# A change to a kernel

A Trainium2 kernel in raw Bass. Each change is traced through the code before it is run; then its result is given, and at the end why.

## The inputs

From the reference program:

~~~python
kernel_name = 'mk_sandwich_d1_jaxref_r8_7156fe'
_drawn_inputs = setup_inputs
def setup_inputs(seed: int=0):
    np.random.seed(seed)
    _w = jnp.asarray
    def _L0_attn_setup():
        import jax, jax.numpy as jnp
        import numpy as np
        N_EMBD = 128
        N_HEAD = 16
        HEAD_SIZE = 64
        LN_EPS = 0.001
        key = jax.random.key(seed)
        ks = jax.random.split(key, 7)
        B, S, D, H, E = (4, 256, N_EMBD, N_HEAD, HEAD_SIZE)
        x = jax.random.normal(ks[0], (B, S, D), dtype=jnp.float32)
        scale = 1.0 / np.sqrt(D)
        Wq = jax.random.normal(ks[1], (H, D, E), dtype=jnp.float32) * scale
        Wk = jax.random.normal(ks[2], (H, D, E), dtype=jnp.float32) * scale
        Wv = jax.random.normal(ks[3], (H, D, E), dtype=jnp.float32) * scale
        Wo = jax.random.normal(ks[4], (H * E, D), dtype=jnp.float32) * scale
        gamma = jnp.ones((D,), dtype=jnp.float32)
        beta = jnp.zeros((D,), dtype=jnp.float32)
        return {'x': x, 'Wq': Wq, 'Wk': Wk, 'Wv': Wv, 'Wo': Wo, 'gamma': gamma, 'beta': beta}
    _L0_attn_in = _L0_attn_setup()
    def _L0_ffn_setup():
        import jax, jax.numpy as jnp
        import numpy as np
        S, B, H, F, E, K = (256, 4, 128, 512, 8, 2)
        key = jax.random.key(seed)
        k1, k2, k3, k4 = jax.random.split(key, 4)
        scale_h = 1.0 / np.sqrt(H)
        scale_f = 1.0 / np.sqrt(F)
        return {'x': jax.random.normal(k1, (S, B, H), dtype=jnp.float32), 'router_w': jax.random.normal(k2, (H, E), dtype=jnp.float32) * scale_h, 'w1': jax.random.normal(k3, (E, H, F), dtype=jnp.float32) * scale_h, 'w2': jax.random.normal(k4, (E, F, H), dtype=jnp.float32) * scale_f}
    _L0_ffn_in = _L0_ffn_setup()
    _d = {'L0_attn_x': _L0_attn_in['x'], 'L0_attn_Wq': _L0_attn_in['Wq'], 'L0_attn_Wk': _L0_attn_in['Wk'], 'L0_attn_Wv': _L0_attn_in['Wv'], 'L0_attn_Wo': _L0_attn_in['Wo'], 'L0_attn_gamma': _L0_attn_in['gamma'], 'L0_attn_beta': _L0_attn_in['beta'], 'L0_ffn_router_w': _L0_ffn_in['router_w'], 'L0_ffn_w1': _L0_ffn_in['w1'], 'L0_ffn_w2': _L0_ffn_in['w2']}
    _x0 = _d['L0_attn_x']
    _d['L0_attn_x'] = jax.random.normal(jax.random.fold_in(jax.random.key(seed), 1), (16, 256, 128), dtype=_x0.dtype)
    del _x0
    return _d
def setup_inputs(seed=0):
    import zlib
    import numpy as np
    out = dict(_drawn_inputs(seed))
    spreads = {'L0_attn_gamma': (1.0, 0.2), 'L0_attn_beta': (0.0, 0.1)}
    factors = {}
    for name, (base, spread) in spreads.items():
        noise = np.random.default_rng([zlib.crc32(name.encode()), seed]).standard_normal(out[name].shape)
        drawn = base * np.exp(spread * noise) if base else spread * noise
        out[name] = jnp.asarray(drawn.astype(out[name].dtype))
    for name, factor in factors.items():
        out[name] = (out[name] * factor).astype(out[name].dtype)
    return out
~~~

## The kernel

This version passes the check below. Parts that the changes do not touch are left out, as marked.

~~~python
from contextlib import ExitStack
import concourse.bass as bass
from concourse import mybir
ALU = mybir.AluOpType
ACT = mybir.ActivationFunctionType
F32 = mybir.dt.float32
F32R = mybir.dt.float32r
BF16 = mybir.dt.bfloat16
U32 = mybir.dt.uint32
I32 = mybir.dt.int32
AX_X = mybir.AxisListType.X
P = 128
# ... lines 13 to 15 left out
def sandwich_kernel(nc, x, wq, wk, wv, wo, gamma, beta, router_w, w1, w2, out):
    B, S, D = x.shape
    H, _, E = wq.shape
    NE, _, F = w1.shape
    T = S // P
    NP = H // 2
# ... lines 22 to 35 left out
    REC = D + 4
    C_ID, C_GATE = D, D + 1
    UNUSED = TILES - K * N // ROWS
    assert (D, E, T, NP, F) == (P, P // 2, 2, 8, 512) and NT % GT == 0
    x_tiles = x.rearrange("b (p t) d -> b p t d", p=P)
    sent = nc.dram_tensor("sent_rows", ((NE + 1) * CAP, REC), F32, kind="Internal").ap()
    back = nc.dram_tensor("expert_rows", (K * N + (NE + UNUSED) * ROWS, D), F32, kind="Internal").ap()
    back_groups = back[0:K * N, :].rearrange("(r g b p t) d -> r g p b t d", r=K, g=NG, p=P, t=T)
    out_groups = out.rearrange("(g b) (p t) d -> g p b t d", g=NG, p=P)
    with ExitStack() as ctx:
# ... lines 46 to 50 left out
        def sem(name):
            if name not in sems:
                sems[name] = ctx.enter_context(nc.semaphore(name))
            return sems[name]
# ... lines 55 to 60 left out
        wo_sb = sb("wo_sb", [P, NP, D])
# ... lines 62 to 64 left out
        w2_sb = sb("w2_sb", [P, NE, NF, D])
        rw_sb = sb("rw_sb", [P, NE])
        gamma_t = sb("gamma_t", [P, T, D])
        beta_t = sb("beta_t", [P, T, D])
# ... lines 69 to 74 left out
        x_in = sb("x_in", [P, T, D])
        x_res = sb("x_res", [P, T, D])
        xn = sb("xn", [P, T, D])
        xn_res = sb("xn_res", [P, T, D])
# ... lines 79 to 89 left out
        hT = sb("hT", [P, 2, S])
        shift = sb("shift", [P, 2, GT])
        x1 = sb("x1", [P, NT, D])
        att = sb("att", [P, T, D])
        z1 = sb("z1", [P, T, D])
        z2 = sb("z2", [P, T, D])
        z3 = sb("z3", [P, T, D])
# ... lines 97 to 100 left out
        xf = sb("xf", [P, T, D])
        rec = [sb(f"rec{r}", [P, T, REC]) for r in range(K)]
        xfT = sb("xfT", [P, S])
# ... lines 104 to 114 left out
        before = sb("before", [P, 2 * T * NE])
# ... lines 116 to 123 left out
        earlier = sb("earlier", [P, P], BF16)
# ... lines 125 to 145 left out
        got = sb("got", [P, RING, 2, REC])
        gT = wv_hi[:].rearrange("p (s i r) -> p s i r", s=2, i=2)
        w1_e = wqk_hi[:].rearrange("p i c -> p (i c)").rearrange("p (s i f) -> p s i f", s=2, i=2)
        hidT = sb("hidT", [P, 2, NF, ROWS])
        yo = v_sb[:].rearrange("p t c -> p (t c)")[:, 0:RING * ROWS].rearrange("p (k t d) -> p k t d", k=RING, t=2)
        zz = w1_in[:].rearrange("p e f -> p (e f)").rearrange("p (s r k d) -> p s r k d", s=4, r=K, k=GT)
        zn = hidT[:, 0].rearrange("p c r -> p (c r)").rearrange("p (s k d) -> p s k d", s=2, k=GT)
        y_out = sb("y_out", [P, 2, GT, D])
        SC = [ctx.enter_context(nc.psum_tensor(f"SC{n}", [P, 2, 512], F32)) for n in range(2)]
        PT0, PT1O, M, A = (bank(n) for n in ("PT0", "PT1O", "M", "A"))
        O = PT1O[:, S:2 * S]
        LATE_Q, EARLY_Q = slice(0, S), slice(S, S + P)
        qk_mm, qk_sb = sem("qk_mm"), sem("qk_sb")
        s_mm = sem("s_mm")
        mx = sem("mx")
        exp_done = sem("exp_done")
        rc, nrm = sem("rc"), sem("nrm")
        t0_mm, t1_mm = sem("t0_mm"), sem("t1_mm")
        pt0_sb, pt1_sb = sem("pt0_sb"), sem("pt1_sb")
        pv_mm, o_sb = sem("pv_mm"), sem("o_sb")
        got_ld = [sem(f"got_ld{k}") for k in range(RING)]
        back_st = [sem(f"back_st{k}") for k in range(RING)]
        zz_ld = [sem(f"zz_ld{k}") for k in range(4)]
        out_st = [sem(f"out_st{k}") for k in range(2)]
        v_mm, v_done = sem("v_mm"), sem("v_done")
        wq_ld = [sem(f"wq_ld{g}") for g in range(2)]
        wk_ld = [sem(f"wk_ld{g}") for g in range(2)]
        w1_in_f, w1_hi_f, w1_lo_f = (w[:].rearrange("p e f -> p (e f)") for w in (w1_in, w1_hi, w1_lo))
        W1_BATCHES = 2
        W1_SLICE = NE * F // (NP * W1_BATCHES)
        block = ctx.enter_context(nc.Block())
        out_bank, rows_bank = A[:, 0:2 * D], PT0[:, 0:ROWS]
# ... lines 178 to 183 stand in the diff
                for b in range(B + LAG):
                    body(b)
            return run
        def half_cols(g):
            return slice(g * H * E // 2, (g + 1) * H * E // 2)
        def there(b, back=0):
            return not isinstance(b, int) or 0 <= b - back < B
        STEPS = NP // 2
        def v_turn(b, u):
            if u == STEPS - 1:
                return (0, 0, 4 * b + 5) if there(b, -1) else None
            return ((1, 0, 4 * b + 2), (0, 1, 4 * b + 3), (1, 1, 4 * b + 4))[u]
        def is_last(b):
            return isinstance(b, int) and b == B - 1
        def at(b, n, size):
            return slice(b * n, b * n + size) if isinstance(b, int) else bass.ds(b * n, size)
        @block.sync
        def _(sp):
            sp.dma_start(x_in[:], x_tiles[0]).then_inc(sem("x_in_ld"), 16)
            def load_qk(g):
                hs = slice(8 * g, 8 * g + 8)
                for i, (src, loaded) in enumerate(((wq, wq_ld[g]), (wk, wk_ld[g]))):
                    sp.dma_start(wqk_in[:, i, half_cols(g)].rearrange("p (h e) -> p h e", h=8),
                                 src[hs].rearrange("h d e -> d h e")).then_inc(loaded, 16)
            load_qk(0)
            sp.dma_start(wv_in[:].rearrange("p (h e) -> p h e", h=H),
                         wv.rearrange("h d e -> d h e")).then_inc(sem("wv_ld"), 16)
            load_qk(1)
            sp.dma_start(wo_sb[:], wo.rearrange("(c p) d -> p c d", p=P)).then_inc(sem("wo_ld"), 16)
            for t in range(T):
                sp.dma_start(gamma_t[:, t, :], gamma.rearrange("(a d) -> a d", a=1).broadcast_to([P, D]))\
                    .then_inc(sem("gb_ld"), 16)
                sp.dma_start(beta_t[:, t, :], beta.rearrange("(a d) -> a d", a=1).broadcast_to([P, D]))\
                    .then_inc(sem("gb_ld"), 16)
            sp.dma_start(rw_sb[:], router_w).then_inc(sem("ffn_ld"), 16)
# ... lines 219 to 291 left out
        def _(pe):
            mm = nc.tensor.matmul
            def x_transpose(b):
                pe.wait_ge(sem("xn_done"), b + 1)
                for t in range(T):
                    last = nc.tensor.transpose(M[:, t * P:(t + 1) * P], xn[:, t, :], ident[:])
# ... lines 298 to 300 left out
            def product3(dst, a_hi, a_lo, b_hi, b_lo, start=True):
                mm(dst, a_hi, b_hi, start=start, stop=False, skip_group_check=True)
                mm(dst, a_hi, b_lo, start=False, stop=False, skip_group_check=True)
                return mm(dst, a_lo, b_hi, start=False, stop=True, skip_group_check=True)
            def qk_proj(c, dst=M):
                cs = slice(c * P, (c + 1) * P)
                for i in range(2):
                    last = product3(dst[:, i * S:(i + 1) * S], wqk_hi[:, i, cs], wqk_lo[:, i, cs],
                                    xt_hi[:], xt_lo[:], start=(i == 0))
                last.then_inc(qk_mm, 1)
            def v_proj(t, half_of_heads):
                cols = slice(half_of_heads * 512, half_of_heads * 512 + 512)
                ts = slice(t * P, (t + 1) * P)
                product3(M[:, :], xt_hi[:, ts], xt_lo[:, ts], wv_hi[:, cols], wv_lo[:, cols]).then_inc(v_mm, 1)
            def scores(par):
                heads = [(k, slice(k * E, (k + 1) * E)) for k in range(2)]
                for k, r in heads:
                    mm(SC[par][:, k, LATE_Q], qk[r, par, 0, P:S], qk[r, par, 1, :], start=True, stop=False,
                       skip_group_check=True)
                for k, r in heads:
                    mm(SC[par][:, k, EARLY_Q], qk[r, par, 0, 0:P], qk[r, par, 1, 0:P], start=False, stop=False,
                       skip_group_check=True)
            def masks(par):
                for k in range(2):
                    last = mm(SC[par][:, k, P:S + P], ident_bf[:], mask[:].rearrange("p n t -> p (n t)"),
                              start=False, stop=True, skip_group_check=True)
                last.then_inc(s_mm, 1)
            def pv(c, par):
                for t, src, cols in ((0, pT0, slice(par * S, (par + 1) * S)),
                                     (1, pT1, slice(par * S + P, (par + 1) * S))):
                    for k in range(2):
                        h = 2 * c + k
                        last = mm(PT1O[k * E:(k + 1) * E, cols], v_sb[:, t, h * E:(h + 1) * E], src[:, par, k, :],
                                  start=(t == 0), stop=(t == 1), skip_group_check=True)
                return last
            def pv_two(c):
# ... lines 337 to 348 stand in the diff
                for k in range(2):
                    last = nc.tensor.transpose(PT1O[:, par * S + k * P:par * S + (k + 1) * P], prob[:, slot, k, 2, :],
                                               ident[:])
                last.then_inc(t1_mm, 1)
                for k in range(2):
                    nc.tensor.transpose(PT0[:, k * S:k * S + P], prob[:, slot, k, 0, :], ident[:])
                    last = nc.tensor.transpose(PT0[:, k * S + P:(k + 1) * S], prob[:, slot, k, 1, :], ident[:])
                last.then_inc(t0_mm, 1)
            def rows_transpose(dst, r):
                pe.wait_ge(sem("xf_done"), r + 1)
# ... lines 359 to 369 stand in the diff
            pe.wait_ge(sem("wqk_lo"), 2)
            qk_proj(0)
            qk_proj(1, PT0)
            pe.wait_ge(sem("mask_ok"), 1)
            pe.wait_ge(qk_sb, 1)
            scores(0)
            pe.wait_ge(qk_sb, 2)
            scores(1)
            masks(0)
            masks(1)
            pe.wait_ge(sem("wv_ok"), 1)
            pe.wait_ge(sem("wo_ld"), 16)
            def step(b, u):
                k = STEPS * b + u
                p = 2 * k
                c = 2 * u
                more = u < STEPS - 1 or there(b, -1)
                if u == 1 and there(b, 2):
                    pe.wait_ge(pt0_sb, p - 2)
                    rows_transpose(PT0, b - 2)
                if more:
                    if k >= 1:
                        pe.wait_ge(v_done, 4 * b + 1 + u)
                    if u == STEPS - 1:
                        pe.wait_ge(sem("xt_split"), b + 2)
                    if k == 1:
                        pe.wait_ge(sem("wqk_lo"), 4)
                    qk_proj((c + 2) % NP)
                if k >= 1:
                    pe.wait_ge(nrm, p - 1)
                    if k >= 2:
                        pe.wait_ge(o_sb, k - 1)
                        pe.wait_ge(pt0_sb, p - 2)
                    if u == 1 and there(b, 2):
                        pe.wait_ge(sem("xfT_sb"), b - 1)
                    p_transpose(p - 2)
# ... lines 406 to 417 stand in the diff
                if k >= 2:
# ... lines 419 to 424 stand in the diff
                if more:
# ... lines 426 to 433 stand in the diff
                if k >= 1:
                    pe.wait_ge(nrm, p)
# ... lines 436 to 441 stand in the diff
                        pe.wait_ge(qk_sb, p + 4)
                    v_proj(turn[0], turn[1])
                if k >= 1:
                    pe.wait_ge(pt0_sb, p)
                    pe.wait_ge(pt1_sb, p)
                    pe.wait_ge(v_done, 4 * b if u == 0 else 4 * b + 2 if u < 3 else 4 * b + 4)
                    pv_two((c - 2) % NP)
                if more:
                    pe.wait_ge(qk_sb, p + 4)
                    pe.wait_ge(exp_done, p + 1)
                    scores(0)
                    pe.wait_ge(exp_done, p + 2)
                    scores(1)
                    masks(0)
                    masks(1)
            def batch(b):
                if not there(b):
                    for j in range(NP):
                        closing(b, j)
                        epilogue_tile(b, j)
                    return
                for u in range(STEPS):
                    step(b, u)
                if is_last(b):
                    end = NP * B
                    pe.wait_ge(nrm, end - 1)
                    pe.wait_ge(pt0_sb, end - 2)
                    pe.wait_ge(o_sb, STEPS * B - 1)
                    p_transpose(end - 2)
                    first_rows()
                    pe.wait_ge(nrm, end)
                    pe.wait_ge(pt0_sb, end - 1)
                    pe.wait_ge(pt1_sb, end - 1)
                    p_transpose(end - 1)
                    pe.wait_ge(exp_done, end)
                    up(0, 0)
            def closing(b, j):
# ... lines 479 to 484 stand in the diff
                    pv_two(NP - 2)
                if b == B and j == 1:
# ... lines 487 to 496 stand in the diff
            def rows_before(r, dst, fresh):
                pe.wait_ge(sem("sel_ok"), r + 1)
                if r:
                    pe.wait_ge(sem("before_sb"), r)
                groups = [(0, [(earlier, 0)]), (1, [(earlier, 1), (ones_bf, 0)]), (2, [(ones_bf, 0), (ones_bf, 1)])]
                for g, terms in groups:
                    for n, (lhs, t) in enumerate(terms):
                        last = mm(dst[:, g * NE:(g + 1) * NE], lhs[:], sel_bf[:, t, :],
                                  start=(fresh and g == 0), stop=(n == len(terms) - 1), skip_group_check=True)
                last.then_inc(sem("before_mm"), 1)
            w2f = w2_sb[:].rearrange("p e c d -> p (e c d)")
            assert F == NF * D
            def experts(first, n):
                return list(nc.values_load_multi_w_load_instructions(
                    expert_of[0:1, at(first, 1, n)], engines=[mybir.EngineType.PE], min_val=0,
                    max_val=(NE - 1) * F,
                    skip_runtime_bounds_check_because="the table's entries are clamped to the last expert")[1])
            def rows_T(n, k, it, dst):
                pe.wait_ge(got_ld[k], 16 * (it + 1))
                if not (isinstance(n, int) and n < 2):
                    pe.wait_ge(sem("g_split"), n)
                for t in range(2):
                    last = nc.tensor.transpose(dst[:, t * P:(t + 1) * P], got[:, k, t, 0:D], ident[:])
                last.then_inc(sem("gT_mm"), 1)
            def up(n, s):
                pe.wait_ge(sem("w1_e"), n + 1)
                pe.wait_ge(sem("g_split"), n + 1)
                if not (isinstance(n, int) and n < 2):
                    pe.wait_ge(sem("gelu"), 2 * n - 2)
                for c in range(NF):
                    fs = slice(c * P, (c + 1) * P)
# ... lines 528 to 532 left out
            def down(n, s, e):
                pe.wait_ge(sem("gelu"), 2 * n + 2)
                if isinstance(n, int) and n == 0:
                    pe.wait_ge(sem("att_done"), B)
# ... lines 537 to 539 left out
                for t in range(2):
                    for c in range(NF):
                        last = mm(out_bank[:, t * D:(t + 1) * D], hidT[:, s, c, t * P:(t + 1) * P],
                                  w2_e[:, c * D:(c + 1) * D], start=(t == 0 and c == 0), stop=(c == NF - 1),
                                  skip_group_check=True)
                last.then_inc(sem("out_mm"), 1)
            def ahead_step(it, k):
# ... lines 547 to 549 left out
                if isinstance(n, int) and n == 0:
                    pe.wait_ge(pt0_sb, NP * B)
# ... lines 552 to 559 left out
            def first_rows():
                pe.wait_ge(sem("w1_ok"), NP * W1_BATCHES)
# ... lines 562 to 564 left out
                rows_T(0, 0, 0, M[:, 0:ROWS])
                rows_T(1, 1, 0, M[:, ROWS:2 * ROWS])
            def epilogue_tile(b, j):
                n = (b - B) * NP // 2 + j // 2
# ... lines 569 to 581 left out
            for g in range(NG):
# ... lines 583 to 585 left out
                for r in range(K):
                    last = mm(sum_bank[g % 4][:], ident[:], zz[:, g % 4, r].rearrange("p t d -> p (t d)"),
# ... lines 588 to 590 left out
        def _(dve):
# ... lines 592 to 600 left out
            def normalise(kind, dst, src, tiles):
                for t in range(tiles):
                    last = v.tensor_scalar(dst[:, t, :], src[:, t, :], mv[kind][:, t, 0:1], rstd[kind][:, t:t + 1],
# ... lines 604 to 616 left out
            def maxima(p):
                par = p % 2
                dve.wait_ge(s_mm, p + 1)
                v.tensor_reduce(nmax[:, par, 1, :], SC[par][:, :, EARLY_Q], AX_X, ALU.max, negate=True)
                v.tensor_reduce(nmax[:, par, 0, :], SC[par][:, :, LATE_Q], AX_X, ALU.max, negate=True).then_inc(mx, 1)
            def normalise_pair(p):
                slot, par = p % 4, p % 2
                dve.wait_ge(exp_done, p + 1)
                v.reciprocal(rden[:, par], den[:, par]).then_inc(rc, 1)
                dve.wait_ge(rc, p + 1)
                v.tensor_tensor(prob[:, slot, :, 1:3, :], prob[:, slot, :, 1:3, :],
                                rden[:, par, 0, :].unsqueeze(2).unsqueeze(3).broadcast_to([P, 2, 2, P]), ALU.mult)
                v.tensor_tensor(prob[:, slot, :, 0, :], prob[:, slot, :, 0, :],
                                rden[:, par, 1, :].unsqueeze(2).broadcast_to([P, 2, P]), ALU.mult).then_inc(nrm, 1)
            def pT1_copy(p):
                par = p % 2
                dve.wait_ge(t1_mm, p + 1)
                v.tensor_copy(pT1[:, par], PT1O[:, par * S:(par + 1) * S].rearrange("p (k s) -> p k s", k=2))\
                    .then_inc(pt1_sb, 1)
            def qk_low(g):
                cs = half_cols(g)
                for i, scale in enumerate((float(E) ** -0.5, 1.0)):
                    dve.wait_ge(sem("wqk_h"), 2 * g + i + 1)
                    v.scalar_tensor_tensor(wqk_lo[:, i, cs], wqk_in[:, i, cs], scale, wqk_hi[:, i, cs].bitcast(F32),
                                           ALU.mult, ALU.subtract).then_inc(sem("wqk_lo"), 1)
            dve.wait_ge(sem("rstd_x"), 1)
            normalise("x", xn, x_in, T).then_inc(sem("xn_done"), 1)
            qk_low(0)
            x_split(0)
            dve.wait_ge(sem("wv_h"), 1)
            v.tensor_tensor(wv_lo[:], wv_in[:], wv_hi[:].bitcast(F32), ALU.subtract).then_inc(sem("wv_ok"), 1)
            def step(b, u):
                p = 2 * (STEPS * b + u)
                first = p == 0
                maxima(p)
# ... lines 652 to 659 stand in the diff
                if first:
                    qk_low(1)
# ... lines 662 to 679 stand in the diff
                if u == 0:
                    if there(b, 2):
                        router(b - 2, 1)
                    if there(b, 3):
                        counts_copy(b - 3, True)
                        dispatch(b - 3)
# ... lines 686 to 693 stand in the diff
                    if there(b, -1):
                        dve.wait_ge(v_mm, 4 * b + 4)
# ... lines 696 to 703 stand in the diff
            def batch(b):
                if there(b):
                    for u in range(STEPS):
                        step(b, u)
                    if is_last(b):
                        normalise_pair(NP * B - 1)
                        pT1_copy(NP * B - 2)
                        first_splits()
                    return
                for j in range(NP):
                    if b == B and j == 0:
                        pT1_copy(NP * B - 1)
                        counts_copy(B - 3, True)
                    if b == B:
                        if j == 1:
                            attended(b - 1)
                            attention_stats(b - 1)
                        if j == 2:
                            first_norm(b - 1)
                        if j == 3:
                            second_stats(b - 1)
                        if j == 5:
                            finish(b - 1)
                            router(B - 1, 0)
                    if not (b == B + 1 and j == 0):
                        router(b - 2, j)
                    if b == B and j == 0:
                        dispatch(B - 3)
                    if j == NP - 1:
                        dispatch(b - 2)
                    if j == 6:
                        counts_copy(b - 2, False)
                    if b == B + 1 and j == NP - 1:
                        late_table(0)
                    n = (b - B) * NP // 2 + j // 2
                    if n == 0 and j == 0:
                        w1_at[:] = experts(2, RING)
                    if j % 2 == 0:
                        tile_step(n, n, w1_at[n])
            def counts_copy(r, attending):
                dve.wait_ge(sem("before_mm"), r + 1)
                v.tensor_copy(before[:, 0:(T + 1) * NE], before_out(attending)).then_inc(sem("before_sb"), 1)
            def over_e(a):
                return a.unsqueeze(2).broadcast_to([P, T, NE])
            def router(r, j):
                if j == 0:
                    rows = x1[:, at(r, T, T), :]
                    dve.wait_ge(sem("x1_done"), r + 1)
                    for t in range(T):
                        v.bn_stats(stat["f"][:, t, :], rows[:, t, :])
                    dve.drain()
                    moments("f", T).then_inc(sem("mv_f"), 1)
                if j == 1:
                    rows = x1[:, at(r, T, T), :]
                    dve.wait_ge(sem("rstd_f"), r + 1)
                    if not (isinstance(r, int) and r == 0):
                        dve.wait_ge(sem("rec_ok"), r)
                    for t in range(T):
                        q = v.tensor_scalar(xf[:, t, :], rows[:, t, :], mv["f"][:, t, 0:1],
# ... lines 763 to 769 stand in the diff
                    v.tensor_tensor(lg[:], logits, over_e(rmax[:]), ALU.subtract).then_inc(sem("lg_done"), 1)
                if j == 4:
                    dve.wait_ge(sem("rexp"), r + 1)
                    v.tensor_reduce(rsum[:], ex[:], AX_X, ALU.add)
                    dve.drain()
                    v.reciprocal(rrs[:], rsum[:])
                    dve.drain()
                    v.tensor_tensor(pr[:], ex[:], over_e(rrs[:]), ALU.mult)
                    dve.drain()
                    for t in range(T):
                        v.max(top[:, t, :], pr[:, t, :])
                    dve.drain()
                    for t in range(T):
                        v.max_index(topi[:, t, :], top[:, t, :], pr[:, t, :])
                if j == 5:
                    dve.drain()
                    v.tensor_copy(topf[:], topi[:])
                    dve.drain()
                    for k in range(K):
                        v.tensor_tensor(sel[k][:], iota_e[:], over_e(topf[:, :, k]), ALU.is_equal)
                    dve.drain()
                    v.tensor_tensor(sel_bf[:], sel[0][:], sel[1][:], ALU.add).then_inc(sem("sel_ok"), 1)
                if j == 6:
                    if not (isinstance(r, int) and r == 0):
                        dve.wait_ge(sem("sent_st"), 16 * K * T * r)
                    for k in range(K):
                        v.tensor_copy(rec[k][:, :, C_GATE], top[:, :, k])
                        v.tensor_copy(rec[k][:, :, C_ID].bitcast(I32), ids[:, k, :])
            def dispatch(r):
                dve.drain()
                v.tensor_scalar(ids[:], ids[:], float(S), None, ALU.add)
                v.tensor_tensor(place[:], before[:, 0:T * NE].rearrange("p (t e) -> p t e", t=T),
                                base[:].unsqueeze(1).broadcast_to([P, T, NE]), ALU.add)
                dve.drain()
                v.tensor_tensor(base[:], base[:], before[:, T * NE:(T + 1) * NE], ALU.add)
                for k in range(K):
                    v.tensor_tensor(picked[:, k], place[:], sel[k][:], ALU.mult)
                dve.drain()
                v.tensor_reduce(slot_f[:], picked[:], AX_X, ALU.add)
                dve.drain()
                v.tensor_copy(slot[:], slot_f[:]).then_inc(sem("slot_ok"), 1)
            def x_stats(b):
                dve.wait_ge(sem("x_in_ld"), 16 * b + 16)
                layer_stats("x", x_in, T, b + 1)
            def x_normalise(b):
                dve.wait_ge(sem("rstd_x"), b + 1)
                dve.wait_ge(sem("xn_kept"), b)
# ... lines 817 to 822 stand in the diff
                dve.wait_ge(sem("att_done"), b + 1)
                layer_stats("a", att, T, b + 1)
            def first_norm(b):
                dve.wait_ge(sem("rstd_a"), b + 1)
                normalise("a", z1, att, T).then_inc(sem("z1_done"), 1)
                if is_last(b):
                    dve.drain()
                    v.tensor_tensor(z2[:], z1[:], gamma_t[:], ALU.mult)
                    dve.drain()
                    v.tensor_tensor(z2[:], z2[:], beta_t[:], ALU.add).then_inc(sem("z2_done"), 1)
            def second_stats(b):
                dve.wait_ge(sem("z2_done"), b + 1)
                layer_stats("z", z2, T, b + 1)
            def finish(b):
                dve.wait_ge(sem("rstd_z"), b + 1)
                normalise("z", z3, z2, T).then_inc(sem("z3_done"), 1)
                if is_last(b):
                    dve.drain()
                    dve.wait_ge(sem("x_res_ld"), 16 * B)
                    v.tensor_tensor(x1[:, at(b, T, T), :], x_res[:], z3[:], ALU.add).then_inc(sem("x1_done"), 1)
            dve.wait_ge(sem("consts_ok"), 1)
            v.tensor_copy(base[:], base0[:])
            def count_tiles(round_up):
                v.tensor_tensor(cnt_f[:], base[0:1, :], base0[0:1, :], ALU.subtract)
                dve.drain()
                v.tensor_scalar(cnt_i[:], cnt_f[:], float(round_up), None, ALU.add)
            def to_float():
                v.tensor_scalar(cnt_i[:], cnt_i[:], ROWS.bit_length() - 1, None, ALU.logical_shift_right)
                dve.drain()
                v.tensor_copy(n_tiles[:], cnt_i[:])
            def spans(n, per_expert):
# ... lines 854 to 935 left out
            def first_splits():
                dve.wait_ge(sem("gT_mm"), 2)
                for n in range(2):
                    split_rows(n, n, M[:, n * ROWS:(n + 1) * ROWS])
# ... lines 940 to 958 left out
            for g in range(NG + 2):
                if g < NG:
                    o = f"o{g % 2}"
                    dve.wait_ge(sem("z_sum"), g + 1)
                    for t in range(GT):
                        v.bn_stats(stat[o][:, t, :], sum_bank[g % 4][:, t * D:(t + 1) * D])
# ... lines 965 to 984 left out
        def _(act):
            a = nc.scalar
            def xt_copy(b):
                act.wait_ge(sem("xt_mm"), b + 1)
                a.activation(xt_st[:].rearrange("d (p t) -> d t p", t=T), M[:, 0:S].rearrange("d (t p) -> d t p", t=T),
                             ACT.Copy).then_inc(sem("xt_st"), 1)
            def qk_copy(p, src=M):
                act.wait_ge(qk_mm, p + 1)
                a.activation(qk[:, p % 2], src[:].rearrange("p (i s) -> p i s", i=2), ACT.Copy).then_inc(qk_sb, 1)
            def exps_early(p, k):
                slot, par = p % 4, p % 2
                act.wait_ge(mx, p + 1)
                return a.activation(prob[:, slot, k, 0, :], SC[par][:, k, EARLY_Q], ACT.Exp,
                                    bias=nmax[:, par, 1, k:k + 1], accum_out=den[:, par, 1, k:k + 1])
            def exps_late(p, k):
                slot, par = p % 4, p % 2
                act.wait_ge(mx, p + 1)
                return a.activation(prob[:, slot, k, 1:3, :].rearrange("p n t -> p (n t)"), SC[par][:, k, LATE_Q],
                                    ACT.Exp, bias=nmax[:, par, 0, k:k + 1], accum_out=den[:, par, 0, k:k + 1])
# ... lines 1004 to 1006 left out
            def v_copy(n, t, half_of_heads):
                act.wait_ge(v_mm, n)
                a.activation(v_sb[:, t, half_of_heads * 512:half_of_heads * 512 + 512], M[:], ACT.Copy)\
                    .then_inc(v_done, 1)
            def o_copy(k):
                act.wait_ge(pv_mm, k)
                a.activation(hT[:].rearrange("c n (t p) -> c n t p", t=T), PT1O[:].rearrange("c (n p t) -> c n t p", n=2, t=T),
                             ACT.Copy).then_inc(o_sb, 1)
            def xfT_copy(src, r):
                act.wait_ge(sem("xfT_mm"), r + 1)
                a.activation(xfT[:], src[:, 0:S], ACT.Copy).then_inc(sem("xfT_sb"), 1)
            def router_exp(r):
                act.wait_ge(sem("lg_done"), r + 1)
                a.activation(ex[:], lg[:], ACT.Exp).then_inc(sem("rexp"), 1)
            def records(r):
                if r:
                    act.wait_ge(sem("sent_st"), 16 * K * T * r)
                for k in range(K):
                    last = a.activation(rec[k][:, :, 0:D], xf[:], ACT.Copy)
                last.then_inc(sem("rec_ok"), 1)
            def qk_high(g):
                cs = half_cols(g)
                for i, (loaded, scale) in enumerate(((wq_ld[g], float(E) ** -0.5), (wk_ld[g], 1.0))):
                    act.wait_ge(loaded, 16)
                    a.activation(wqk_hi[:, i, cs], wqk_in[:, i, cs], ACT.Copy, scale=scale)\
                        .then_inc(sem("wqk_h"), 1)
            qk_high(0)
            xt_copy(0)
            act.wait_ge(sem("wv_ld"), 16)
            a.activation(wv_hi[:], wv_in[:], ACT.Copy).then_inc(sem("wv_h"), 1)
            qk_copy(0)
            qk_copy(1, PT0)
            qk_high(1)
            def step(b, u):
                k = STEPS * b + u
                p = 2 * k
                more = u < STEPS - 1 or there(b, -1)
                if u == 1 and there(b, 2):
                    xfT_copy(PT0, b - 2)
# ... lines 1046 to 1067 stand in the diff
                exps_late(p + 1, 1).then_inc(exp_done, 1)
                turn = v_turn(b, u)
                if turn:
# ... lines 1071 to 1076 stand in the diff
                if there(b):
                    for u in range(STEPS):
                        step(b, u)
                    if is_last(b):
                        pT0_copy(NP * B - 2)
                        pT0_copy(NP * B - 1)
                        gelu(0, 0)
                    return
                for j in range(NP):
                    if j == 2:
                        xfT_copy(M, b - 2)
                    if b == B and j == 0:
                        o_copy(STEPS * B)
                    if j == 3:
                        router_exp(b - 2)
                    if j == 5:
                        records(b - 2)
                    n = (b - B) * NP // 2 + j // 2
                    if j % 2 == 0:
                        gelu(n + 1, (n + 1) % 2)
                    else:
                        gated(n, n, 0)
            def gelu(n, s):
                for u in range(2):
                    act.wait_ge(sem("up_mm"), 2 * n + u + 1)
                    if not (isinstance(n, int) and n < 2):
                        act.wait_ge(sem("out_mm"), n - 1)
                    a.activation(hidT[:, s, 2 * u:2 * u + 2, :].rearrange("p c r -> p (c r)"), SC[s][:, u, :],
                                 ACT.Gelu_apprx_tanh).then_inc(sem("gelu"), 1)
            def gated(n, k, it):
                act.wait_ge(sem("out_mm"), n + 1)
                if not (isinstance(it, int) and it == 0):
                    act.wait_ge(back_st[k], 32 * it)
                for t in range(2):
                    last = a.activation(yo[:, k, t, :], out_bank[:, t * D:(t + 1) * D], ACT.Copy,
# ... lines 1112 to 1135 left out
            for g in range(NG):
# ... lines 1137 to 1140 left out
                for t in range(GT):
                    last_op = a.activation(zn[:, h, t, :], sum_bank[g % 4][:, t * D:(t + 1) * D], ACT.Identity,
# ... lines 1143 to 1145 left out
        def _(pool):
# ... lines 1147 to 1193 left out
                    pool.wait_ge(sem("att_done"), b + 1)
# ... lines 1195 to 1225 left out
            def split_w1(b, first):
# ... lines 1227 to 1230 left out
                for j in range(first, min(first + 3, NP)):
                    n = NP * (b - 1) + j
                    cs = slice(n * W1_SLICE, (n + 1) * W1_SLICE)
                    pool.wait_ge(qk_mm, NP * b + j + 2)
# ... lines 1235 to 1299 left out
~~~

## The check

Each version is built for the chip and then run in the instruction-level simulator with its race detector on. The run must end, and the outputs must be finite and agree with the reference within bounds. A version can fail by a data race, a semaphore race, a deadlock, NaN or inf, wrong values, a read of memory that it has not written, or a refusal by the build. The simulator fills memory that was never written with NaN and refuses most reads of bytes that still belong to an earlier tile. The race detector takes semaphore waits and drains, with what follows from them, as order. Queue order serves between TensorE's matmuls and transposes, except in the row-tile case below; on another engine it does not order a compute instruction's write after an earlier compute instruction's read, whatever the distance. It also counts as data races, when nothing orders them, two engines on one PSUM bank and 32-partition quadrant, reads included; two matmuls from different row tiles of one tiling mode into one bank and quadrant; and two Pool instructions in which different Q7 cores both read or both write the same 16 partitions, the cores being counted from each operand's start partition. A wait on an engine's compute instruction covers its earlier compute instructions. Most reads of SBUF or PSUM bytes last written under another tensor's name are refused, padding included.

## Change 1, to the kernel above

~~~diff
--- before.py
+++ after.py
@@ -178,6 +178,8 @@
         sum_bank = (SC[0][:, 0], SC[0][:, 1], SC[1][:, 0], SC[1][:, 1])
         def before_out(attending):
             return (A[:, T * D:] if attending else O)[:, 0:(T + 1) * NE]
+        def logits_out(attending):
+            return A[:, T * D + (T + 1) * NE:T * D + (2 * T + 1) * NE] if attending else M[:, 0:T * NE]
         LAG = 2
         def over_batches(body):
             def run(eng):
@@ -337,12 +339,11 @@
                 pv(c, 0)
                 pv(c + 1, 1).then_inc(pv_mm, 1)
             def w_o(c):
-                for par in range(2):
-                    for t in range(T):
-                        last = mm(A[:, t * D:(t + 1) * D], hT[:, par, t * P:(t + 1) * P], wo_sb[:, c + par, :],
-                                  start=(c == 0 and par == 0 and t == 0), stop=(c + par == NP - 1),
-                                  skip_group_check=True)
-                if c == NP - 2:
+                par = c % 2
+                for t in range(T):
+                    last = mm(A[:, t * D:(t + 1) * D], hT[:, par, t * P:(t + 1) * P], wo_sb[:, c, :],
+                              start=(c == 0 and t == 0), stop=(c == NP - 1), skip_group_check=True)
+                if c == NP - 1:
                     last.then_inc(sem("wo_mm"), 1)
             def p_transpose(p):
                 slot, par = p % 4, p % 2
@@ -359,11 +360,11 @@
                 for t in range(T):
                     last = nc.tensor.transpose(dst[:, t * P:(t + 1) * P], xf[:, t, :], ident[:])
                 last.then_inc(sem("xfT_mm"), 1)
-            def logits(r):
+            def logits(r, dst, fresh):
                 pe.wait_ge(sem("xfT_sb"), r + 1)
                 for t in range(T):
-                    last = mm(M[:, t * NE:(t + 1) * NE], xfT[:, t * P:(t + 1) * P], rw_sb[:],
-                              start=(t == 0), stop=True, skip_group_check=True)
+                    last = mm(dst[:, t * NE:(t + 1) * NE], xfT[:, t * P:(t + 1) * P], rw_sb[:],
+                              start=(fresh and t == 0), stop=True, skip_group_check=True)
                 last.then_inc(sem("logit_mm"), 1)
             pe.wait_ge(sem("xt_st"), 1)
             pe.wait_ge(sem("xt_split"), 1)
@@ -406,12 +407,6 @@
                 if k == 0:
                     pe.wait_ge(qk_sb, 3)
                     v_proj(0, 0)
-                if u == 0 and there(b, 3):
-                    rows_before(b - 3, before_out(True), False)
-                if u == 1 and there(b, 2):
-                    if more:
-                        pe.wait_ge(qk_sb, p + 3)
-                    logits(b - 2)
                 if u == 2 and there(b, -1):
                     pe.wait_ge(qk_sb, p + 3)
                     x_transpose(b + 1)
@@ -419,6 +414,8 @@
                     pe.wait_ge(o_sb, k - 1)
                     if u == 2 and there(b, 1):
                         pe.wait_ge(sem("att_done"), b)
+                        if there(b, 2):
+                            pe.wait_ge(sem("lg_done"), b - 1)
                     if u == 1 and there(b, 3):
                         pe.wait_ge(sem("before_sb"), b - 2)
                     w_o((c - 4) % NP)
@@ -426,8 +423,6 @@
                     pe.wait_ge(qk_sb, p + 3)
                     if k == 0:
                         pe.wait_ge(v_done, 1)
-                    if u == 1 and there(b, 2):
-                        pe.wait_ge(sem("lg_done"), b - 1)
                     if u == 2 and there(b, -1):
                         pe.wait_ge(sem("xt_st"), b + 2)
                     qk_proj((c + 3) % NP)
@@ -436,6 +431,12 @@
                     pe.wait_ge(pt0_sb, p - 1)
                     pe.wait_ge(pt1_sb, p - 1)
                     p_transpose(p - 1)
+                if k >= 2:
+                    w_o((c - 3) % NP)
+                if u == 0 and there(b, 3):
+                    rows_before(b - 3, before_out(True), False)
+                if u == 1 and there(b, 2):
+                    logits(b - 2, logits_out(True), False)
                 turn = v_turn(b, u)
                 if turn:
                     if more:
@@ -479,6 +480,7 @@
                 if b == B and j == 0:
                     pe.wait_ge(o_sb, STEPS * B - 1)
                     w_o(NP - 4)
+                    w_o(NP - 3)
                     rows_before(B - 3, before_out(True), False)
                     pe.wait_ge(pt0_sb, NP * B)
                     pe.wait_ge(pt1_sb, NP * B)
@@ -487,10 +489,11 @@
                     pe.wait_ge(o_sb, STEPS * B)
                     pe.wait_ge(sem("before_sb"), B - 2)
                     w_o(NP - 2)
+                    w_o(NP - 1)
                 if j == 2:
                     rows_transpose(M, b - 2)
                 if j == 3:
-                    logits(b - 2)
+                    logits(b - 2, logits_out(False), True)
                 if j == 6:
                     pe.wait_ge(o_sb, STEPS * B)
                     rows_before(b - 2, before_out(False), True)
@@ -652,8 +655,6 @@
                 if not first:
                     pT1_copy(p - 2)
                     normalise_pair(p - 1)
-                if u == 1 and there(b, 2):
-                    router(b - 2, 3)
                 maxima(p + 1)
                 if not first:
                     pT1_copy(p - 1)
@@ -662,18 +663,21 @@
                     x_stats(1)
                 if u == 0 and there(b, 2):
                     router(b - 2, 0)
-                if u == 1 and there(b, 1):
-                    attended(b - 1)
+                if u == 1:
+                    if there(b, 1):
+                        attended(b - 1)
+                    if there(b, 2):
+                        router(b - 2, 3)
                 if u == 2:
                     if there(b, 1):
                         first_norm(b - 1)
                     if there(b, 2):
-                        router(b - 2, 5)
+                        router(b - 2, 4)
                 if u == 3:
                     if there(b, 1):
                         finish(b - 1)
                     if there(b, 2):
-                        router(b - 2, 6)
+                        router(b - 2, 5)
                 if is_last(b) and u == STEPS - 1:
                     first_experts()
                 normalise_pair(p)
@@ -686,8 +690,6 @@
                 if u == 1:
                     if there(b, 1):
                         attention_stats(b - 1)
-                    if there(b, 2):
-                        router(b - 2, 4)
                     if there(b, -1):
                         x_normalise(b + 1)
                 if u == 2:
@@ -696,8 +698,11 @@
                         x_split(b + 1)
                     if there(b, 1):
                         second_stats(b - 1)
-                if u == 3 and there(b, -2):
-                    x_stats(b + 2)
+                if u == 3:
+                    if there(b, -2):
+                        x_stats(b + 2)
+                    if there(b, 2):
+                        router(b - 2, 6)
                 if is_last(b) and u in (1, 2):
                     for piece in range(3):
                         early_table(3 * (u - 1) + piece)
@@ -763,7 +768,7 @@
                                             rstd["f"][:, t:t + 1], ALU.subtract, ALU.mult)
                     q.then_inc(sem("xf_done"), 1)
                 if j == 3:
-                    logits = M[:, 0:T * NE].rearrange("p (t e) -> p t e", t=T)
+                    logits = logits_out(there(r + 2)).rearrange("p (t e) -> p t e", t=T)
                     dve.wait_ge(sem("logit_mm"), r + 1)
                     v.tensor_reduce(rmax[:], logits, AX_X, ALU.max)
                     dve.drain()
@@ -817,6 +822,8 @@
                 normalise("x", xn, x_in, T).then_inc(sem("xn_done"), 1)
             def attended(b):
                 dve.wait_ge(sem("wo_mm"), b + 1)
+                if there(b, 1) and there(b, -1):
+                    dve.wait_ge(sem("logit_mm"), b)
                 v.tensor_tensor(att[:], xn_res[:], A[:, 0:T * D].rearrange("p (t d) -> p t d", t=T), ALU.add)\
                     .then_inc(sem("att_done"), 1)
             def attention_stats(b):
@@ -1046,22 +1053,20 @@
                 if more:
                     qk_copy(p + 2)
                 exps_early(p, 0)
-                exps_late(p, 0)
                 if k == 0:
                     v_copy(1, 0, 0)
                 if u == 2 and there(b, -1):
                     act.wait_ge(sem("xt_split"), b + 1)
                     xt_copy(b + 1)
+                exps_late(p, 0)
                 if k >= 1:
                     pT0_copy(p - 2)
-                if u == 1 and there(b, 2):
-                    router_exp(b - 2)
-                exps_late(p, 1)
                 if more:
                     qk_copy(p + 3)
-                exps_early(p, 1).then_inc(exp_done, 1)
+                exps_late(p, 1)
                 if k >= 1:
                     pT0_copy(p - 1)
+                exps_early(p, 1).then_inc(exp_done, 1)
                 exps_early(p + 1, 0)
                 exps_late(p + 1, 0)
                 exps_early(p + 1, 1)
@@ -1071,6 +1076,8 @@
                     v_copy(turn[2], turn[0], turn[1])
                 if k >= 1:
                     o_copy(k)
+                if u == 1 and there(b, 2):
+                    router_exp(b - 2)
                 if u == 2 and there(b, 2):
                     records(b - 2)
             def batch(b):
~~~

### Trace

1. Hunks in order.
- `logits_out`: new view, A columns 280 to 295 in the attention part, M[0:16] in the tail.
- `w_o(c)`: one head pair per call, par = c % 2; `wo_mm` at c = 7.
- `logits(r, dst, fresh)`: destination and start flag become arguments.
- PE step: `rows_before` and `logits` move down, after a second call `w_o((c - 3) % NP)`; the `lg_done` wait moves from u = 1 (M) to u = 2 (A).
- `closing`: a second `w_o` in j = 0 and j = 1; tail logits in M with a start.
- DVE: router parts 3, 4, 5, 6 go to u = 1 middle, u = 2 middle, u = 3 middle, u = 3 end; `attended` gains a `logit_mm` wait.
- ACT: `exps_late(p, 0)` goes after `xt_copy`; `pT0_copy(p - 1)` goes before `exps_early(p, 1)`; `router_exp` goes to the end of u = 1.

2. Shapes. NE = 8 and T = 2, so `before_out` takes 24 columns, 256 to 279, and the logits take 16, 280 to 295. Bank A has 512 fp32 columns. The matmul operands are as before. No overlap.

3. `w_o` coverage. u = 2 (c = 4) calls w_o(0) and w_o(1); u = 3 calls 2 and 3; the next u = 0 calls 4 and 5; u = 1 calls (2-4)%8 = 6 and (2-3)%8 = 7. After the last batch, closing j = 0 calls 4 and 5 and j = 1 calls 6 and 7. Each pair occurs once, with hT half c % 2 and `wo_sb[:, c]`, and the single start is at c = 0, t = 0.

4. Does the late w_o(c-3) read hT after `o_copy` has replaced it? hT is filled by `o_copy(k)`, which waits `pv_mm` >= k. That count comes from `pv_two` at the end of PE step k, after both w_o calls of the step. MATMULs complete in program order by the Trainium skill's TensorE page, so the wait covers those reads. w_o itself follows `o_sb` >= k - 1. Closing j = 1 waits `o_sb` >= STEPS*B before both calls. Closed.

5. Bits in A. Logits and counts use no start in the attention part. The Trainium skill's PSUM page says that a matmul without `first_mm` overwrites where the bit is clear, and that `first_mm` clears the whole bank in the quadrants written. w_o(0) in batch b-1, u = 2 writes 128 partitions and clears all of A. Counts at (b, u = 0) and logits at (b, u = 1) are the next writes of their columns, and the next w_o(0) is at (b, u = 2). Batch 2's first logits follow the clear in batch 1; batch 3's follow that in batch 2. A second term of a counts group adds, as intended, because the first set the bit. w_o(1) to w_o(7) add on columns 0 to 255. In the tail, counts B-3 follow the clear in batch B-1. Values hold.

6. Bank A conflicts, PE writes against DVE reads.
- (b, u = 0): `rows_before(b - 3)` is PE's last A write of the step. `counts_copy` waits `before_mm` >= b-2. PE's next A write, w_o(6), waits `before_sb` >= b-2.
- (b, u = 1): w_o(6), w_o(7) (`wo_mm` = b), logits (`logit_mm` = b-1). Could `attended(b - 1)` read A while logits are being written? With b' = b-1 it waits `logit_mm` >= b', which is b-1. For b = 1 there are no logits, and `there(0, 1)` skips the wait. For b' = B-1 the tail logits are in M, and `there(B - 1, -1)` is false.
- Router part 3 then reads A on DVE as well. PE's next write is w_o(0) at u = 2, after `att_done` >= b and, for b >= 2, `lg_done` >= b-1. `lg_done` sits on the last logits read.
- Tail: w_o(6) waits `before_sb` >= B-2; `down(0)` waits `att_done` >= B.
Each handover has its wait.

7. Bank choice on both engines. DVE uses `logits_out(there(r + 2))`; r = b-2 gives there(b). It is true for b < B and for a symbolic b, and false at B and B+1. PE passes True in `step` and False in `closing`. They agree, and the start flags agree too.

8. M without logits. At u = 1, qk_proj(c+3) waits `qk_sb` >= p+3, so ACT's read of M is finished. v_proj then waits `qk_sb` >= p+4, and no DVE reader of M is left in the attention part. Removing the old `lg_done` wait is harmless.

9. Deadlock, batch 3, u = 1: k = 13, p = 26. PE needs `xfT_sb` 2, `before_sb` 1, `qk_sb` 29, `nrm` 26, `pt0_sb` 25 and `pt1_sb` 25 to reach logits.
- DVE gives pt1 25 by `pT1_copy(24)` and nrm 26 by `normalise_pair(25)`, both before `attended`.
- `pT1_copy(25)` needs t1 26 from `p_transpose(25)`, which PE issues just before w_o(7).
- ACT gives pt0 25 by `pT0_copy(24)`, after `exps_late(26, 0)`, which needs only `maxima(26)`.
- `normalise_pair(26)` after `attended` is not needed by PE in this step. No cycle.

10. ACT order. `pT0_copy(25)` waits t0 26, from `p_transpose(25)`, which uses pair 25 and not the exponentials of pair 26 that now follow it. `exps_early(p, 1)` is still the last of the pair's four, so `exp_done` covers den, prob and SC. At u = 2 `xt_copy` waits for `x_transpose`, which needs `qk_sb` >= p+3 from the earlier `qk_copy(p + 2)` and xn from DVE's u = 1. Nothing there needs `exps_late(p, 0)`.
At k = 0, `v_copy(1, 0, 0)` still precedes `qk_copy(3)`, and qk_proj(3) waits `v_done` 1.

11. `router_exp` at the end of ACT's u = 1 waits `lg_done`, which DVE raises in the middle of u = 1. DVE part 4, in u = 2, waits `rexp`. The ACT work ahead of it, `o_copy(13)`, needs `pv_two`, whose pt1 26 is from DVE's u = 1. No loop. ex may be rewritten because `lg_done` r+1 follows the earlier reads on DVE; lg may be, because part 4 waited `rexp`.

12. Is a moved DVE part short of a drain or a source? Part 4 ends on `max_index`; part 5 opens with `dve.drain()`, and part 6 comes after that. top is rewritten behind part 4's drains, well after part 6's read. `sel_bf` of r is written at (r+2, u = 3); PE read the earlier one at u = 0, and `counts_copy` waited `before_mm`. Part 6 precedes `dispatch(r)`, in the next batch's u = 0, whose opening drain protects ids. `rows_before` gets `sel_ok` from the previous batch's u = 3, before it can block.
Pool's lines and those of the table helpers are partly left out; the order of the DVE statistics feeding `rstd` is unchanged.

13. xfT: logits now read it later on PE, but the next `xfT_copy` waits an `xfT_mm` raised by a later PE transpose. No wait for the rw_sb load is among the printed lines, and logits run later than before. Closed as far as printed.

14. Weighing. No fault is found. The riskiest new access is the logits write in bank A while `attended` may read that bank; `dve.wait_ge(sem("logit_mm"), b)` orders it on one side, and the `lg_done` wait before w_o(0) on the other. What remains is unseen lines. The forecast is a pass.

Verdict before the run: it passes the check (chance of passing: 90 in 100).

### Result

The version passed the check. It also gave the right result on a Trainium2 chip.

## Why change 1 passed

A near version failed with a data race:

~~~text
PsumBankConflict: PSUM bank conflict (core 0): DVE READ(A) and the earlier PE WRITE(A) both use PSUM bank 7, partitions 0-31, and nothing orders them: the earlier instruction is PE instruction #496 and engine DVE is only synchronized with PE instructions through #494.
Prior Instruction I-1154 :  PE Matmult out=[dt.float32@A_set+288:[[512, 128], [1, 8]]] in=[dt.float32@rw_sb_set:[[8, 128], [1, 8]], dt.float32@xfT_set+128:[[256, 128], [1, 128]]] start_tensor_calc=False stop_tensor_calc=True tile_size=(128, 128) tile_position=(0, 0)  update:S[logit_mm]++1
[cut]
~~~

From that version to this one:

~~~diff
--- before.py
+++ after.py
@@ -823,4 +823,6 @@
             def attended(b):
                 dve.wait_ge(sem("wo_mm"), b + 1)
+                if there(b, 1) and there(b, -1):
+                    dve.wait_ge(sem("logit_mm"), b)
                 v.tensor_tensor(att[:], xn_res[:], A[:, 0:T * D].rearrange("p (t d) -> p t d", t=T), ALU.add)\
                     .then_inc(sem("att_done"), 1)
~~~

The easiest break is bank A at u = 1. PE issues `w_o((c - 3) % NP)`, whose c = 7 call raises `wo_mm`, and then `logits(b - 2, logits_out(True), False)`, both into A. On DVE, `attended` without its added wait would wait only `wo_mm` for its own columns 0 to 255, so it could read A while the logits matmuls still write columns 280 to 295. Disjoint columns do not help: the rule, stated in the check and in the Trainium skill's PSUM page, goes by bank and 32-partition quadrant.

`dve.wait_ge(sem("logit_mm"), b)` in `attended` closes it. In batch b the call is `attended(b - 1)`, so the wait is for b - 1, which is what `logits(b - 2)` brings the semaphore to.

The near version lacks exactly these two lines. Its message names a PE matmul writing `A_set+288`, the second tile's logits (280 + 8), with `logit_mm` on it. DVE is synchronised only through #494, likely the matmul that raises `wo_mm`, while the logits matmul is #496.

On the other side, PE's next writer of A, w_o(0) at u = 2, waits `att_done` and `lg_done`.

The trace in hindsight. The forecast was right. Step 6 decided it: it asked whether `attended` meets the logits write and closed it with the `logit_mm` wait, the very line the near version lacks.

Step 8 is false where it says "no DVE reader of M is left in the attention part": `first_splits` reads M on DVE in the last batch. It runs after that batch's steps and waits `gT_mm` >= 2, so step 8's conclusion about u = 1 holds.

Step 13 shows no wait for the `rw_sb` load, and step 12 rests on partly unseen Pool and table lines. The simulator pass settles both as far as the checker goes; the chip run gave the right result.

To carry over. When a matmul output is moved into free columns of a bank that another engine already reads, check that every reader of that bank is ordered before or after the new write, and that the next writer waits for every reader, even where the columns are disjoint.
